# GNN levels: biases moved out of the matmuls into a broadcast add and an accumulating DMA, and column work trimmed to the real nodes

A Trainium2 kernel in raw Bass, reviewed for correctness before it was run.

## The reference

~~~python
import numpy as np
import jax
import jax.numpy as jnp
def _softmax(x, axis=-1):
    return jax.nn.softmax(x, axis=axis)
def _gelu(x):
    return jax.nn.gelu(x, approximate=True)
def _silu(x):
    return jax.nn.silu(x)
def _sigmoid(x):
    return jax.nn.sigmoid(x)
def _layernorm(x, axis=-1, eps=1e-05):
    m = jnp.mean(x, axis=axis, keepdims=True)
    v = jnp.var(x, axis=axis, keepdims=True)
    return (x - m) / jnp.sqrt(v + eps)
def _scatter_add(tgt, idx, src, axis=0):
    return tgt.at[idx].add(src)
def _segment_sum(src, seg, n):
    return jax.ops.segment_sum(src, seg, n)
kernel_name = 'mk_gnn_ffn_d1_gnn_r32_0107b0'
def setup_inputs(seed: int=0):
    np.random.seed(seed)
    _w = jnp.asarray
    def _rec_inputs():
        import jax
        import jax.numpy as jnp
        _gk = jax.random.key(seed)
        x = -8.776e-05 + 1 * jax.random.normal(jax.random.fold_in(_gk, 1), (625, 256), jnp.float32)
        src = jax.random.randint(jax.random.fold_in(_gk, 2), (20000,), 0, 625, jnp.int32)
        dst = jnp.minimum((625 * jax.random.uniform(jax.random.fold_in(_gk, 3), (20000,)) ** 2.0).astype(jnp.int32), 19999)
        _o = jnp.argsort(dst, stable=True)
        src = src[_o]
        dst = dst[_o]
        return (x, src, dst)
    x, src, dst = _rec_inputs()
    def _L0_gnn_setup():
        import jax, jax.numpy as jnp
        import numpy as np
        N = 625
        E = 10000
        DIN = 256
        DOUT = 256
        L = 3
        def _edge_conv(x, src, dst, W, b):
            xi = x[dst]
            xj = x[src]
            m = jnp.concatenate([xi, xj - xi], axis=-1) @ W + b
            s = jax.ops.segment_sum(m, dst, num_segments=N)
            cnt = jax.ops.segment_sum(jnp.ones((dst.shape[0],), m.dtype), dst, num_segments=N)
            return s / jnp.maximum(cnt, 1.0)[:, None]
        key = jax.random.key(seed)
        ks = jax.random.split(key, 4 + 2 * L)
        x = jax.random.normal(ks[0], (N, DIN), dtype=jnp.float32)
        edge_index = jax.random.randint(ks[1], (2, E), 0, N, dtype=jnp.int64)
        scale = 0.05
        inp = {'x': x, 'edge_index': edge_index}
        din = DIN
        for l in range(L):
            inp[f'W{l}'] = jax.random.normal(ks[2 + l], (2 * din, DOUT), dtype=jnp.float32) * scale
            inp[f'b{l}'] = jnp.zeros((DOUT,), dtype=jnp.float32)
            din = DOUT
        cat_dim = DIN + L * DOUT
        inp['Wf'] = jax.random.normal(ks[2 + L], (cat_dim, DOUT), dtype=jnp.float32) * scale
        inp['bf'] = jnp.zeros((DOUT,), dtype=jnp.float32)
        return inp
    _L0_gnn_all = _L0_gnn_setup()
    _L0_gnn_in = {k: v for k, v in _L0_gnn_all.items() if k in ('W0', 'b0', 'W1', 'b1', 'W2', 'b2', 'Wf', 'bf')}
    del _L0_gnn_all
    def _L0_ffn_setup():
        import jax, jax.numpy as jnp
        import numpy as np
        B, S, D, E, H, K = (4, 128, 256, 8, 512, 2)
        key = jax.random.key(seed)
        ks = jax.random.split(key, 6)
        x = jax.random.normal(ks[0], (B, S, D), jnp.float32)
        Wg = jax.random.normal(ks[1], (D, E), jnp.float32) * 0.02
        bg = jnp.zeros((E,), jnp.float32)
        W1 = jax.random.normal(ks[2], (E, D, H), jnp.float32) * 0.02
        b1 = jnp.zeros((E, H), jnp.float32)
        W2 = jax.random.normal(ks[3], (E, H, D), jnp.float32) * 0.02
        b2 = jnp.zeros((E, D), jnp.float32)
        return {'x': x, 'Wg': Wg, 'bg': bg, 'W1': W1, 'b1': b1, 'W2': W2, 'b2': b2}
    _L0_ffn_all = _L0_ffn_setup()
    _L0_ffn_in = {k: v for k, v in _L0_ffn_all.items() if k in ('Wg', 'bg', 'W1', 'b1', 'W2', 'b2')}
    del _L0_ffn_all
    return {'x': x, 'src': src, 'dst': dst, 'L0_gnn_W0': _L0_gnn_in['W0'], 'L0_gnn_b0': _L0_gnn_in['b0'], 'L0_gnn_W1': _L0_gnn_in['W1'], 'L0_gnn_b1': _L0_gnn_in['b1'], 'L0_gnn_W2': _L0_gnn_in['W2'], 'L0_gnn_b2': _L0_gnn_in['b2'], 'L0_gnn_Wf': _L0_gnn_in['Wf'], 'L0_gnn_bf': _L0_gnn_in['bf'], 'L0_ffn_Wg': _L0_ffn_in['Wg'], 'L0_ffn_bg': _L0_ffn_in['bg'], 'L0_ffn_W1': _L0_ffn_in['W1'], 'L0_ffn_b1': _L0_ffn_in['b1'], 'L0_ffn_W2': _L0_ffn_in['W2'], 'L0_ffn_b2': _L0_ffn_in['b2']}
def reference(x, src, dst, L0_gnn_W0, L0_gnn_b0, L0_gnn_W1, L0_gnn_b1, L0_gnn_W2, L0_gnn_b2, L0_gnn_Wf, L0_gnn_bf, L0_ffn_Wg, L0_ffn_bg, L0_ffn_W1, L0_ffn_b1, L0_ffn_W2, L0_ffn_b2):
    import jax
    import jax.numpy as jnp
    def _L0_gnn_ref(x, edge_index, W0, b0, W1, b1, W2, b2, Wf, bf):
        import jax, jax.numpy as jnp
        import numpy as np
        N = 625
        E = 10000
        DIN = 256
        DOUT = 256
        L = 3
        def _edge_conv(x, src, dst, W, b):
            xi = x[dst]
            xj = x[src]
            m = jnp.concatenate([xi, xj - xi], axis=-1) @ W + b
            s = jax.ops.segment_sum(m, dst, num_segments=N)
            cnt = jax.ops.segment_sum(jnp.ones((dst.shape[0],), m.dtype), dst, num_segments=N)
            return s / jnp.maximum(cnt, 1.0)[:, None]
        src, dst = (edge_index[0], edge_index[1])
        xs = [x]
        h = x
        for W, b in ((W0, b0), (W1, b1), (W2, b2)):
            h = jax.nn.relu(_edge_conv(h, src, dst, W, b))
            xs.append(h)
        cat = jnp.concatenate(xs, axis=-1)
        return cat @ Wf + bf
    def _L0_ffn_ref(x, Wg, bg, W1, b1, W2, b2):
        import jax, jax.numpy as jnp
        import numpy as np
        B, S, D, E, H, K = (4, 128, 256, 8, 512, 2)
        Bv, Sv, Dv = x.shape
        gate_scores = x @ Wg + bg
        _, idx = jax.lax.top_k(gate_scores, K)
        mask = jax.nn.one_hot(idx, E, dtype=x.dtype).sum(axis=-2)
        xf = x.reshape(-1, Dv)
        mf = mask.reshape(-1, E)
        h = jax.nn.gelu(jnp.einsum('td,edh->teh', xf, W1) + b1[None], approximate=False)
        y = jnp.einsum('teh,ehd->ted', h, W2) + b2[None]
        out = jnp.einsum('ted,te->td', y, mf)
        return out.reshape(Bv, Sv, Dv)
    edge_index = jnp.stack([src, dst])
    x = x + _L0_gnn_ref(_layernorm(x, axis=-1), edge_index, L0_gnn_W0, L0_gnn_b0, L0_gnn_W1, L0_gnn_b1, L0_gnn_W2, L0_gnn_b2, L0_gnn_Wf, L0_gnn_bf)
    x = x + _L0_ffn_ref(_layernorm(x, axis=-1)[None], L0_ffn_Wg, L0_ffn_bg, L0_ffn_W1, L0_ffn_b1, L0_ffn_W2, L0_ffn_b2)[0]
    return x
_drawn_inputs = setup_inputs
def setup_inputs(seed=0):
    import zlib
    import numpy as np
    out = dict(_drawn_inputs(seed))
    spreads = {'L0_gnn_b0': (0.0, 0.1),
     'L0_gnn_b1': (0.0, 0.1),
     'L0_gnn_b2': (0.0, 0.1),
     'L0_gnn_bf': (0.0, 0.1),
     'L0_ffn_bg': (0.0, 0.1),
     'L0_ffn_b1': (0.0, 0.346),
     'L0_ffn_b2': (0.0, 0.1)}
    factors = {}
    for name, (base, spread) in spreads.items():
        noise = np.random.default_rng([zlib.crc32(name.encode()), seed]).standard_normal(out[name].shape)
        drawn = base * np.exp(spread * noise) if base else spread * noise
        out[name] = jnp.asarray(drawn.astype(out[name].dtype))
    for name, factor in factors.items():
        out[name] = (out[name] * factor).astype(out[name].dtype)
    return out
~~~

## The kernel before

This version passed the check below.

Parts that the change does not touch are left out, as marked.

~~~python
import concourse.bass as bass
from concourse import mybir
from contextlib import ExitStack
import numpy as np
NODES = 625
EDGES = 20000
D = 256
LEVELS = 3
EXPERTS = 8
HID = 512
EPS = 1e-5
P = 128
NT = -(-NODES // P)
NPAD = NT * P
LAST = NODES - (NT - 1) * P
KC = D // P
HC = HID // P
EP = 125
ET = EDGES // EP
EH = 2
EQ = ET // EH
assert EP * ET == EDGES and EQ * EH == ET and EQ <= P
CT = 4
UNITS = ET // CT
UNROLL = 8
RING = 4
TURNS = UNITS // UNROLL
PANES = 4
TURN_W = (9, 10, 13, 17, 19)
CHUNKS = UNROLL + 2 * (UNITS - UNROLL)
KSLOT = NT * max(TURN_W) * CT
SPLIT = 3 * P
SPLIT_CHUNK = UNROLL + 2 * (UNITS - 2 * UNROLL)
# ... lines 34 to 40 left out
def turn_of_chunk(k):
    return 0 if k < UNROLL else 1 + (k - UNROLL) // (2 * UNROLL)
WD = 36
GRING = 2
AW = NPAD + WD
MAX_PASSES = -(-NODES // WD)
LOW = 32
KEY = 1024
assert 2 * CT * EP < 4096
assert GRING * NT * WD * CT <= RING * KSLOT
WARM_GATE, WARM_ROUTE, WARM_GATHER = 6, 22, 14
ROUND = float(2 ** 30)
NOT_PICKED = 4096.0
MAX_TILES = (2 * NODES + EXPERTS * (P - 1)) // P
MAX_PAIRS = MAX_TILES // 2
SLOT_TILES = 2 * (MAX_PAIRS + 2)
SPARE = NODES
FIXED = -(-2 * NODES // P)
AHEAD = 5
assert FIXED % 4 == 2 and SPARE + P <= NPAD + P
def build(nc, x, src, dst, W, B, Wf, bf, Wg, bg, W1, b1, W2, b2, out):
    f32, f32r = mybir.dt.float32, mybir.dt.float32r
    bf16, i32, i16, u32 = mybir.dt.bfloat16, mybir.dt.int32, mybir.dt.int16, mybir.dt.uint32
    ALU = mybir.AluOpType
    ACT = mybir.ActivationFunctionType
    AX = mybir.AxisListType
    ds = bass.ds
    ctx = ExitStack()
    with ctx:
        def sb(name, shape, dt, scope=ctx):
            return scope.enter_context(nc.sbuf_tensor(name, shape, dt))
        def sem(name):
            return ctx.enter_context(nc.semaphore(name))
# ... lines 74 to 91 left out
        x2_rows = nc.dram_tensor("x2_rows", (NPAD + P, D), f32, kind="Internal").ap()
# ... lines 93 to 100 left out
        hot_key = sb("hot_key", [EP, RING * KSLOT], bf16, gnn)
        key_tables = sb("key_tables", [P, NT * sum(TURN_W) * CT], i16, gnn)
        diag = sb("diag", [P, NT, P], f32, gnn)
        w_stage = sb("w_stage", [P, 3, KC, D], f32, gnn)
        w_hi = sb("w_hi", [P, 2, KC, 3 * D], f32r, gnn)
        w_lo = sb("w_lo", [P, 2, KC, 3 * D], f32r, gnn)
        b_rows = sb("b_rows", [P, D], f32, gnn)
        b_split = sb("b_split", [P, D], f32r, gnn)
        row_pick = sb("row_pick", [P, P], f32r, gnn)
        row_mask = sb("row_mask", [P, LEVELS + 1], f32, gnn)
        b0_col = sb("b0_col", [P, KC], f32, gnn)
        a_f = sb("a_f", [P, NT, AW], f32, gnn)
        a_hi = sb("a_hi", [P, NT, AW], f32r, gnn)
        cnt_f = sb("cnt_f", [P, NPAD], f32, gnn)
        cnt_r = sb("cnt_r", [P, NPAD], f32r, gnn)
        deg_col = sb("deg_col", [P, NT], f32, gnn)
        rdeg_col = sb("rdeg_col", [P, NT], f32, gnn)
        b_level = sb("b_level", [P, LEVELS - 1, D], f32r, gnn)
        ut_hi = sb("ut_hi", [P, KC, NPAD], f32r, gnn)
        ut_lo = sb("ut_lo", [P, KC, NPAD], f32r, gnn)
        ys_hi = sb("ys_hi", [P, NT, D], f32r, gnn)
        ys_lo = sb("ys_lo", [P, NT, D], f32r, gnn)
        xn = x1_sb
        src_nat = sb("src_nat", [EQ, EH, EP], i32, gnn)
# ... lines 125 to 200 left out
        bank = [ctx.enter_context(nc.psum_tensor(f"bank{i}", [P, 512], f32)) for i in range(2)]
        cnt_ps = ctx.enter_context(nc.psum_tensor("cnt_ps", [P, 1024], f32))
        bank += [cnt_ps[:, 0:512], cnt_ps[:, 512:1024]]
        bank += [ctx.enter_context(nc.psum_tensor("bank4", [P, 512], f32))]
        g_ps = [ctx.enter_context(nc.psum_tensor(f"g_ps{i}", [P, 512], f32)) for i in range(3)]
        def g_tile(t):
            return g_ps[t // 2][:, (t % 2) * D:(t % 2) * D + D]
        dst_in = sem("dst_in")
# ... lines 209 to 214 left out
        b1_in = sem("b1_in")
        b2_in = sem("b2_in")
        consts = sem("consts")
        x_zeroed = sem("x_zeroed")
        pool_chain = sem("pool_chain")
        w_split = sem("w_split")
        b_zeroed = sem("b_zeroed")
        b_ready = sem("b_ready")
        ffn_consts = sem("ffn_consts")
        vec = sem("vec")
        edge_lo_done = sem("edge_lo_done")
        edge_hi_done = sem("edge_hi_done")
        pos_ready = sem("pos_ready")
        edge_nat_done = sem("edge_nat_done")
# ... lines 229 to 274 left out
        rdeg_ready = sem("rdeg_ready")
        b0_in = sem("b0_in")
        ut_hi_done = sem("ut_hi_done")
        ut_ready = sem("ut_ready")
        ys_done = sem("ys_done")
        ys_hi_done = sem("ys_hi_done")
        ys_ready = sem("ys_ready")
        z_done = sem("z_done")
        g_done = sem("g_done")
        x1_ready = sem("x1_ready")
        sum_ps = sem("sum_ps")
        xc_t_ps = sem("xc_t_ps")
        xc_t_ready = sem("xc_t_ready")
# ... lines 288 to 314 left out
        block = ctx.enter_context(nc.Block())
        x_rows = x[0:(NT - 1) * P, :].rearrange("(t p) d -> p t d", p=P)
        HALVES = [(0, 3 * P), (3 * P, NPAD)]
        Z_OUT = [(h, c) for h in range(2) for c in range(KC)]
        def part(i):
            (h, c) = Z_OUT[i]
            return slice(*HALVES[h]), c
        def xn_bank(i):
            (a, b) = HALVES[Z_OUT[i][0]]
            return (bank[2], bank[3], bank[4], g_ps[0])[i][:, 0:b - a]
        def z_bank(i):
            return bank[i][:, 0:HALVES[Z_OUT[i][0]][1] - HALVES[Z_OUT[i][0]][0]]
        def own0_bank(i):
            (a, b) = HALVES[Z_OUT[i][0]]
            return (g_ps[0], bank[4])[i % 2][:, 0:b - a]
        def ys_bank(l, t):
            return bank[(4, 2, 3, 2, 3)[t] if l == 0 else (4, 2, 3)[t % 3]][:, 0:D]
        COLS = [slice(0, SPLIT), slice(SPLIT, NPAD)]
        def gather_ps(h):
            return (bank[0], g_ps[1])[h][:, 0:D].rearrange("p (k s) -> p k s", k=KC)
        def pairs(eng):
# ... lines 336 to 377 left out
        def _(sp):
# ... lines 379 to 384 left out
            sp.dma_start(dst_nat[:], dst.rearrange("(q j e) -> q j e", j=EH, e=EP)).then_inc(dst_in, 16)
            sp.dma_start(src_nat[:], src.rearrange("(q j e) -> q j e", j=EH, e=EP)).then_inc(src_in, 16)
            sp.wait_ge(x_zeroed, 1)
            sp.dma_start(x_sb[:, 0:NT - 1, :], x_rows).then_inc(x_in, 16)
            sp.dma_start(x_sb[0:LAST, NT - 1, :], x[(NT - 1) * P:NODES, :]).then_inc(x_in, 16)
            load_weights(0)
            sp.wait_ge(b_zeroed, 1)
            for i, b in enumerate(B + [bf]):
                for row in (i, LOW + i):
                    sp.dma_start(b_rows[row:row + 1, :], b.unsqueeze(0)).then_inc(small_in, 16)
            sp.dma_start(b0_col[:], B[0].rearrange("(k p) -> p k", k=KC), allow_slow_non_contiguous=True)\
                .then_inc(b0_in, 16)
            sp.dma_start(wg_sb[:], Wg.rearrange("(k p) e -> p k e", k=KC)).then_inc(ffn_w_in, 16)
            sp.dma_start(bg_bc[:], bg.partition_broadcast(P)).then_inc(ffn_w_in, 16)
            for e in range(EXPERTS):
                sp.dma_start(w1_sb[:, e, :, :], W1[e].rearrange("(k p) h -> p k h", k=KC)).then_inc(ffn_w_in, 16)
                sp.dma_start(w2_sb[:, e, :, :], W2[e].rearrange("(k p) d -> p k d", k=HC)).then_inc(ffn_w_in, 16)
            for l in range(1, LEVELS + 1):
                sp.wait_ge(w_split, l)
                load_weights(l)
                if l == 2:
                    sp.wait_ge(g_added, 1)
                    sp.wait_ge(ut_ready, 4)
                    sp.wait_ge(consts, 9)
                    for e in range(EXPERTS):
                        sp.dma_start(b1_bc[:, e, :], b1[e].partition_broadcast(P)).then_inc(b1_in, 16)
                    sp.dma_start(b2_bc[:], b2.rearrange("e d -> (e d)").partition_broadcast(P)
                                 .rearrange("p (e d) -> p e d", e=EXPERTS)).then_inc(b2_in, 16)
            sp.wait_ge(x1_ready, NT)
            sp.dma_start(out[0:(NT - 1) * P, :].rearrange("(t p) d -> p t d", p=P), x1_sb[:, 0:NT - 1, :])\
                .then_inc(x1_stored, 16)
            sp.dma_start(out[(NT - 1) * P:NODES, :], x1_sb[0:LAST, NT - 1, :]).then_inc(x1_stored, 16)
            sp.dma_start(out[SPARE:, :], x1_sb[:, 0, :]).then_inc(x1_stored, 16)
            sp.wait_ge(x2_f_done, NT)
            sp.dma_start(x2_rows[0:NPAD, :].rearrange("(t p) d -> p t d", p=P), x2_f[:]).then_inc(x2_stored, 16)
            sp.dma_start(x2_rows[NPAD:, :], x2_f[:, 0, :]).then_inc(x2_stored, 16)
            sp.wait_ge(experts_ready, 2)
            more = pairs(sp)
# ... lines 423 to 428 left out
        def _(pool):
            n = [0]
            def chain(ins):
                n[0] += 1
                ins.then_inc(pool_chain, 1)
                pool.wait_ge(pool_chain, n[0])
            pool.memset(x_sb[:, NT - 1, :], 0.0).then_inc(x_zeroed, 1)
            chain(pool.memset(ident[:], 0.0))
            pool.affine_select(out=ident[:], in_=ident[:], compare_op=ALU.not_equal, fill=1.0, base=0,
                               pattern=[[-1, P]], channel_multiplier=1).then_inc(consts, 1)
            pool.iota(count_lo[:], pattern=[[1, P]], base=0, channel_multiplier=0,
                      allow_small_or_imprecise_dtypes=True).then_inc(consts, 1)
            pool.iota(count_key[:], pattern=[[KEY, NT], [1, max(TURN_W)]], base=0, channel_multiplier=0,
                      allow_small_or_imprecise_dtypes=True).then_inc(consts, 1)
            pool.memset(ones_sq[:].bitcast(f32), 1.0).then_inc(consts, 1)
            pool.memset(b_rows[:], 0.0).then_inc(b_zeroed, 1)
            pool.memset(base_floor[:, 0:SPLIT_CHUNK], 0.0)
            pool.memset(base_floor[:, SPLIT_CHUNK:], float(SPLIT))
            for g, w in enumerate(TURN_W):
                last = pool.memset(limit[:, chunks_before(g * UNROLL):chunks_before((g + 1) * UNROLL)], float(w))
            last.then_inc(consts, 1)
            pool.memset(ones_bf[:], 1.0).then_inc(consts, 1)
            pool.iota(steps[:], pattern=[[WD, MAX_PASSES]], base=0, channel_multiplier=0,
                      allow_small_or_imprecise_dtypes=True).then_inc(consts, 1)
            pool.wait_ge(edge_hi_done, 1)
            pool.memset(a_f[:], 0.0).then_inc(a_zeroed, 1)
            chain(pool.memset(tri_bf[:], 0.0))
            pool.affine_select(out=tri_bf[:], in_=tri_bf[:], compare_op=ALU.is_ge, fill=1.0, base=0,
                               pattern=[[-1, P]], channel_multiplier=1).then_inc(consts, 1)
            pool.wait_ge(consts, 1)
            chain(pool.tensor_tensor(row_mask[:], ident[:, 0:LEVELS + 1], ident[:, LOW:LOW + LEVELS + 1], ALU.add))
            pool.tensor_copy(row_pick[:], row_mask[:, LEVELS:].broadcast_to((P, P))).then_inc(b_ready, 1)
            pool.wait_ge(var_ready, 1)
            pool.wait_ge(rstd_rough, 1)
            chain(pool.tensor_tensor(newton[:], rstd[:], rstd[:], ALU.mult))
            chain(pool.tensor_tensor(newton[:], newton[:], var_eps[:], ALU.mult))
            chain(pool.tensor_scalar(newton[:], newton[:], -0.5, 1.5, ALU.mult, ALU.add))
            chain(pool.tensor_tensor(rstd[:], rstd[:], newton[:], ALU.mult))
            chain(pool.tensor_tensor(shift[:], mv[:, :, 0], rstd[:], ALU.mult))
            pool.tensor_scalar(shift[:], shift[:], -1.0, None, ALU.mult).then_inc(rstd_ready, 1)
            pool.wait_ge(small_in, 16 * 2 * (LEVELS + 1))
            chain(pool.tensor_copy(b_split[:], b_rows[:]))
            pool.tensor_tensor(b_split[LOW:2 * LOW, :], b_rows[LOW:2 * LOW, :], b_split[LOW:2 * LOW, :].bitcast(f32),
                               ALU.subtract).then_inc(b_ready, 1)
            pool.wait_ge(b_ready, 2)
            for l in range(1, LEVELS):
                pool.tensor_tensor(b_level[:, l - 1, :], b_split[:].bitcast(f32),
                                   row_mask[:, l:l + 1].broadcast_to((P, D)), ALU.mult).then_inc(b_ready, 1)
            def split_weights(l):
                r = l % 2
                pool.wait_ge(w_in[l], 32 if l < LEVELS else 16)
                if l >= 2:
                    pool.wait_ge(z_done, 4 * (l - 1))
                    pool.wait_ge(g_added, l - 1)
# ... lines 483 to 486 left out
                for i, part in parts:
                    pool.tensor_copy(w_hi[:, r, :, i * D:(i + 1) * D], part).then_inc(pool_chain, 1)
                    n[0] += 1
                pool.wait_ge(pool_chain, n[0])
# ... lines 491 to 498 left out
            pool.wait_ge(max_read, 2)
            pool.wait_ge(consts, 5)
            lo, hi = span_bc[0:1, 0, :], span_bc[0:1, 1, :]
            chain(pool.tensor_tensor(over[:], hi, limit[:], ALU.subtract))
            chain(pool.tensor_tensor(flags[:, 0:CHUNKS], over[:], lo, ALU.subtract))
            chain(pool.tensor_tensor(flags[:, CHUNKS:2 * CHUNKS - 2], hi[:, 0:CHUNKS - 2], lo[:, 2:], ALU.subtract))
            pool.tensor_scalar(flags[:, 2 * CHUNKS - 2:], lo[:, SPLIT_CHUNK:SPLIT_CHUNK + 2], -1.0,
                               float(SPLIT - 1), ALU.mult, ALU.add).then_inc(flagged, 1)
            pool.wait_ge(a_added, 2 * NT)
            pool.iota(iota_key.rearrange("p (n w) i -> p n w i", n=NT),
                      pattern=[[KEY, NT], [1, WD], [0, CT]], base=0, channel_multiplier=0,
                      allow_small_or_imprecise_dtypes=True).then_inc(consts, 1)
            split_weights(1)
            split_weights(2)
            pool.iota(iota_pos[:], pattern=[[1, P], [0, 2 * NT]], base=0, channel_multiplier=0,
                      allow_small_or_imprecise_dtypes=True).then_inc(pos_ready, 1)
            split_weights(3)
            pool.wait_ge(x1_ready, NT)
# ... lines 517 to 575 left out
        def _(act):
            act.wait_ge(consts, 1)
            act.activation(std[:], ident[:, 0:NT], ACT.Sqrt)
            act.activation(a_hi[:, 2:, :], ident[:, 0:1].unsqueeze(2).broadcast_to((P, NT - 2, AW)), ACT.Copy,
                           scale=0.0).then_inc(a_zeroed, 1)
            def key_table(g):
                w = TURN_W[g]
                act.copy(turn_keys(g), count_key[:, :, 0:w].unsqueeze(3).broadcast_to((P, NT, w, CT)))\
                    .then_inc(tables, 1)
            act.wait_ge(consts, 2)
            act.copy(iota_lo[:], count_lo[:].unsqueeze(2).broadcast_to((P, P, CT))).then_inc(tables, 1)
            act.wait_ge(edge_lo_done, 1)
            act.copy(edge_nat[:, 0, :, :], lo_nat[:]).then_inc(edge_nat_done, 1)
            act.wait_ge(consts, 3)
            key_table(0)
            act.wait_ge(edge_t_done, 1)
            act.copy(edge_rel[:, 0, :].rearrange("p (q j) -> p q j", j=EH), edge_cols(0)).then_inc(edge_col_done, 1)
            key_table(1)
            act.wait_ge(a_zeroed, 3)
# ... lines 595 to 614 left out
            act.wait_ge(edge_col_done, 3)
            act.copy(edge_key[:].rearrange("p (q j) -> p q j", j=EH), edge_cols(1)).then_inc(edge_key_done, 1)
            act.wait_ge(var_ready, 1)
            act.activation(std[:], var_eps[:], ACT.Sqrt).then_inc(std_ready, 1)
            def xn_row(t):
                act.activation(xn[:, t, :], x_sb[:, t, :], ACT.Identity, bias=shift[:, t:t + 1], scale=rstd[:, t:t + 1])\
                    .then_inc(xn_ready, 1)
            def w_upper(i):
                act.copy(w_hi[:, 0, :, i * D:(i + 1) * D], w_stage[:, (1, 0, 2)[i], :, :]).then_inc(w_hi_done, 1)
            def ht_upper(i):
                (h, c) = Z_OUT[i]
                act.wait_ge(xn_t_done, i + 1)
                a, b = HALVES[h]
                act.copy(ht_hi[:, c, a:b], xn_bank(i)).then_inc(ht_hi_done, 1)
            def own0_out(i):
                cols, c = part(i)
                act.wait_ge(own0_ps, i + 1)
                act.activation(z0[:, c, cols], own0_bank(i), ACT.Identity, bias=b0_col[:, c:c + 1])\
                    .then_inc(own0_ready, 1)
            def ys_upper(l, t):
                act.wait_ge(ys_done, l * NT + t + 1)
                if l == 0:
                    act.copy(ys_hi[:, t, :], ys_bank(l, t)).then_inc(ys_hi_done, 1)
                else:
                    act.activation(ys_hi[:, t, :], ys_bank(l, t), ACT.Copy, scale=rdeg_col[:, t:t + 1])\
                        .then_inc(ys_hi_done, 1)
            write_chunks(1, 8, 16)
            act.wait_ge(rstd_ready, 1)
            xn_row(0)
            starts = chunk_starts(16)
            for j in range(4):
                write_pair(1, 16 + 2 * j, starts[2 * j:2 * j + 2])
# ... lines 647 to 685 left out
            def gen_write_turn(turn, g):
                for c in range(UNROLL):
                    start = gen_start(act, g * UNROLL + c)
                    act.wait_ge(gen_written, turn * UNROLL + (c + 2))
                    act.wait_ge(gen_done, turn * UNROLL + (c + 1))
                    act.copy(a_f[:, :, ds(start, WD)], gen_pane(c)).then_inc(gen_written, 1)
            act.wait_ge(meta_ready, 1)
            with act.If(general(act) > 0):
                act.sem_inc(gen_written, 2)
                act.wait_ge(gen_ready, 1)
                with act.Fori(0, pass_count(act)) as v:
                    act.wait_ge(gen_base, v + 1)
                    act.sem_inc(pass_begun, 1)
                    with act.Fori(0, TURNS) as g:
                        gen_write_turn(v * TURNS + g, g)
                act.drain().then_inc(gen_complete, 1)
            act.wait_ge(cnt_read, 1)
            act.copy(cnt_r[:], cnt_f[:]).then_inc(cnt_read, 1)
            for l in range(LEVELS):
                for i in range(4):
                    cols, c = part(i)
                    if l == 0:
                        act.wait_ge(z0_ready, i + 1)
                    else:
                        act.wait_ge(z_done, 4 * l + i + 1)
                    act.activation(ut_hi[:, c, cols], z0[:, c, cols] if l == 0 else z_bank(i), ACT.Relu)\
                        .then_inc(ut_hi_done, 1)
                if l == 0:
                    act.wait_ge(rdeg_ready, 1)
                if l < LEVELS - 1:
                    for t in range(NT):
                        ys_upper(l + 1, t)
            for i in range(NT):
                act.wait_ge(xc_t_ps, i + 1)
                act.copy(xc_t[:, :, i * P:(i + 1) * P], xc_bank(i).rearrange("p (k s) -> p k s", k=KC))\
# ... lines 721 to 735 left out
            def h_transposed(s):
                act.wait_ge(t_done, s + 1)
                act.copy(h_t[:], bank[2].rearrange("p (k s) -> p k s", k=HC)).then_inc(h_t_ready, 1)
            def x_gathered(h):
                act.wait_ge(gathered, h + 1)
                act.copy(xt[:, :, h * P:(h + 1) * P], gather_ps(h)).then_inc(xt_ready, 1)
            x_gathered(0)
            gelu(0, 0)
# ... lines 744 to 762 left out
        def _(dve):
# ... lines 764 to 769 left out
            def chain(ins):
                mark(ins)
                wait_marked()
            dve.memset(a_hi[:, 0:2, :].bitcast(f32), 0.0).then_inc(a_zeroed, 1)
            dve.wait_ge(dst_in, 16)
            chain(dve.tensor_reduce(span[:, 0:1], dst_nat[:], AX.XY, ALU.min))
            dve.wait_ge(consts, 1)
            dve.tensor_scalar(span_diag[:, 0, :], ident[0:EQ, 0:EQ], span[:, 0:1], None, ALU.mult)\
                .then_inc(span_ready, 1)
# ... lines 779 to 788 left out
            def relative_keys(t0, c0, c1):
# ... lines 790 to 793 left out
                lo = span_bc[0:EP, 0, c0:c1].unsqueeze(2).unsqueeze(3).broadcast_to((EP, c1 - c0, n_i // EH, EH))
                dve.tensor_tensor(rel, key, lo, ALU.subtract).then_inc(edge_col_done, 1)
            dve.wait_ge(span_ps, 1)
            read_span(0, ALU.min, span_read)
# ... lines 798 to 800 left out
            dve.wait_ge(span_read, 2)
            dve.wait_ge(consts, 5)
            dve.tensor_tensor(base_i[:], span_bc[0:1, 0, :], base_floor[:], ALU.max).then_inc(base_ready, 1)
            def hot_pair(b):
# ... lines 805 to 859 left out
            for i in range(4):
                (a, b), c = HALVES[Z_OUT[i][0]], Z_OUT[i][1]
                dve.wait_ge(ht_hi_done, i + 1)
                dve.tensor_tensor(ht_lo[:, c, a:b], xn_bank(i), ht_hi[:, c, a:b].bitcast(f32),
                                  ALU.subtract).then_inc(ht_ready, 1)
            dve.wait_ge(flagged, 1)
            chain(dve.tensor_reduce(meta[:], flags[:], AX.X, ALU.max))
            dve.tensor_scalar(meta_i[:], meta[:], 0.0, None, ALU.is_ge).then_inc(meta_ready, 1)
            def ys_lower(l, t):
                dve.wait_ge(ys_hi_done, l * NT + t + 1)
                if l == 0:
                    dve.tensor_tensor(ys_lo[:, t, :], ys_bank(l, t), ys_hi[:, t, :].bitcast(f32),
                                      ALU.subtract).then_inc(ys_ready, 1)
                else:
                    dve.scalar_tensor_tensor(ys_lo[:, t, :], ys_bank(l, t), rdeg_col[:, t:t + 1],
                                             ys_hi[:, t, :].bitcast(f32), ALU.mult, ALU.subtract)\
                        .then_inc(ys_ready, 1)
            def add_halves(h, ready):
                dve.wait_ge(a_written, ready)
                for u in range(NT):
                    dve.tensor_tensor(a_hi[:, u, COLS[h]], a_hi[:, u, COLS[h]].bitcast(f32), a_f[:, u, COLS[h]],
                                      ALU.add).then_inc(a_added, 1)
            hot_pair(13)
            hot_pair(14)
# ... lines 884 to 916 left out
            with dve.If(general(dve) > 0):
                for a, op in ((0, ALU.min), (1, ALU.max)):
                    dve.tensor_copy(gen_span[:, a, 0:UNROLL], span_bc[:, a, 0:UNROLL]).then_inc(gen_step, 1)
                    dve.tensor_reduce(gen_span[:, a, UNROLL:], span_bc[:, a, UNROLL:].rearrange("p (c h) -> p c h", h=2),
                                      AX.X, op).then_inc(gen_step, 1)
                dve.wait_ge(consts, 9)
                dve.wait_ge(gen_step, 4)
                dve.tensor_tensor(gen_width, gen_span[0:1, 1, :], gen_span[0:1, 0, :], ALU.subtract).then_inc(gen_step, 1)
                dve.wait_ge(gen_step, 5)
                dve.tensor_reduce(widest, gen_width, AX.X, ALU.max).then_inc(gen_step, 1)
# ... lines 927 to 930 left out
                dve.wait_ge(gen_step, 8)
                dve.memset(a_f[:], 0.0).then_inc(gen_zeroed, 1)
                dve.tensor_copy(passes_i[:], passes).then_inc(gen_ready, 1)
                dve.wait_ge(gen_zeroed, 1)
                dve.wait_ge(gen_ready, 1)
                dve.wait_ge(edge_key_done, 1)
                with dve.Fori(0, pass_count(dve)) as v:
# ... lines 938 to 944 left out
                    dve.tensor_scalar(gen_span[:, 0, :], gen_span[:, 0, :], float(WD), float(NPAD),
                                      ALU.add, ALU.min).then_inc(gen_moved, 1)
                    dve.wait_ge(gen_moved, v + 1)
            dve.wait_ge(cnt_done, 1)
            dve.tensor_copy(cnt_f[:], cnt_ps[:, 0:NPAD]).then_inc(cnt_read, 1)
            dve.wait_ge(cnt_read, 1)
            def scale_own0(i):
                cols, c = part(i)
                dve.wait_ge(own0_ready, i + 1)
                dve.tensor_tensor(z0[:, c, cols], z0[:, c, cols], cnt_f[:, cols], ALU.mult).then_inc(own0_scaled, 1)
            def add_gathered(i):
                cols, c = part(i)
                dve.wait_ge(own0_scaled, i + 1)
                dve.wait_ge(z_done, i + 1)
                dve.tensor_tensor(z0[:, c, cols], z0[:, c, cols], z_bank(i), ALU.add).then_inc(z0_ready, 1)
            def ut_lower(l, i):
                cols, c = part(i)
                dve.wait_ge(ut_hi_done, 4 * l + i + 1)
                dve.scalar_tensor_tensor(ut_lo[:, c, cols], z0[:, c, cols] if l == 0 else z_bank(i), 0.0,
                                         ut_hi[:, c, cols].bitcast(f32), ALU.max, ALU.subtract).then_inc(ut_ready, 1)
            for i in range(4):
                scale_own0(i)
# ... lines 967 to 976 left out
            ut_lower(0, 2)
            ut_lower(0, 3)
            wait_marked()
            chain(dve.tensor_scalar(deg_col[:], deg_col[:], 1.0, None, ALU.max))
            dve.reciprocal(rdeg_col[:], deg_col[:]).then_inc(rdeg_ready, 1)
            dve.wait_ge(rdeg_ready, 1)
            dve.wait_ge(g_added, 1)
            for t in range(NT):
                dve.tensor_tensor(x1_sb[:, t, :], g_tile(t), x_sb[:, t, :], ALU.add).then_inc(x_added, 1)
            for l in range(1, LEVELS):
                for t in range(NT):
                    ys_lower(l, t)
                for i in range(4):
                    ut_lower(l, i)
            dve.wait_ge(x_added, NT)
            for t in range(NT):
                same_bank = [u for u in range(NT) if u // 2 == t // 2]
                dve.wait_ge(g_done, same_bank[-1] + 1)
                dve.scalar_tensor_tensor(x1_sb[:, t, :], g_tile(t), rdeg_col[:, t:t + 1], x1_sb[:, t, :],
                                         ALU.mult, ALU.add).then_inc(x1_ready, 1)
                if t == same_bank[-1]:
                    dve.wait_ge(x1_ready, t + 1)
# ... lines 999 to 1018 left out
            mark(dve.tensor_tensor(score[:], bank[4][:, 0:NT * EXPERTS].rearrange("p (t e) -> p t e", t=NT), mean_sum[:],
                                   ALU.subtract))
            dve.tensor_scalar(rstd[:], rstd_half[:], 2.0, None, ALU.mult).then_inc(shift_ready, 1)
            dve.scalar_tensor_tensor(shift[:], mv[:, :, 0], -2.0, rstd_half[:], ALU.mult, ALU.mult).then_inc(shift_ready, 1)
            wait_marked()
            chain(dve.tensor_tensor(score[:], score[:], bias_std[:], ALU.add))
# ... lines 1025 to 1102 left out
            dve.tensor_tensor(row_in_tile[:].rearrange("p c k s t -> p c (k s) t"),
                              in_tile[:].rearrange("p k s t -> p (k s) t").unsqueeze(1).broadcast_to(parts_of),
                              row_part[:].unsqueeze(2).broadcast_to(parts_of), ALU.mult).then_inc(row_pairs_ready, 1)
            e_of = e_of + experts_of(mybir.EngineType.DVE, 2, FIXED + 1)
            dve.wait_ge(row_ps, 1)
# ... lines 1108 to 1138 left out
        def _(pe):
# ... lines 1140 to 1163 left out
            def own0_product(i):
# ... lines 1165 to 1169 left out
                last.then_inc(own0_ps, 1)
            def g_product(l, t, hi, lo, first=False):
                r, cols = l % 2, slice(t * P, (t + 1) * P)
                for k in range(KC):
# ... lines 1174 to 1204 left out
            for i, (h, c) in enumerate(Z_OUT):
                a, b = HALVES[h]
                for t in range(a // P, b // P):
                    pe.wait_ge(xn_ready, t + 1)
                    last = pe.transpose(xn_bank(i)[:, t * P - a:(t + 1) * P - a], xn[:, t, c * P:(c + 1) * P], ident[:])
                last.then_inc(xn_t_done, 1)
# ... lines 1211 to 1223 left out
            sum_pair(32)
            pe.wait_ge(ys_ready, 1)
            own0_product(1)
            pe.wait_ge(ys_ready, 2)
            ys_product(0, 3)
            sum_pair(34)
            pe.wait_ge(own0_ready, 1)
            own0_product(2)
            sum_pair(36)
            pe.wait_ge(ys_ready, 3)
            ys_product(0, 4)
            sum_pair(38)
            pe.wait_ge(own0_ready, 2)
            own0_product(3)
            def gen_sum_turn(turn, g):
                for c in range(UNROLL):
# ... lines 1240 to 1248 left out
                    pe.matmul(gen_pane(c), ident[:], a_f[:, :, ds(start, WD)], start=False, stop=True,
                              skip_group_check=True).then_inc(gen_done, 1)
            pe.wait_ge(meta_ready, 1)
            is_general = general(pe)
            with pe.If(is_general > 0):
# ... lines 1254 to 1260 left out
                pe.wait_ge(gen_complete, 1)
            pe.wait_ge(ys_ready, NT)
            parts = [slice(0, 512), slice(512, NPAD)]
            def degrees(ones, a_t):
                for u in range(NT):
                    pe.wait_ge(a_added, NT + u + 1)
# ... lines 1267 to 1274 left out
            pe.wait_ge(a_written, CHUNKS)
            def gathered_sum(i, y_parts, a_t, first):
                cols, c = part(i)
                m = slice(c * P, (c + 1) * P)
                for u in range(NT):
                    for y in y_parts:
                        step = pe.matmul(z_bank(i), y[:, u, m], a_t[:, u, cols],
                                         start=first and u == 0 and y is y_parts[0],
                                         stop=u == NT - 1 and y is y_parts[-1], skip_group_check=True)
                step.then_inc(z_done, 1)
            def own_part(l, i, bias, cnt):
                cols, c = part(i)
                m = slice(c * P, (c + 1) * P)
                pe.matmul(z_bank(i), bias[:, l - 1, m], cnt[:, cols], start=True, stop=False, skip_group_check=True)
                for k in range(KC):
                    exact3(z_bank(i), (w_hi[:, l % 2, k, D + c * P:D + (c + 1) * P],
                                       w_lo[:, l % 2, k, D + c * P:D + (c + 1) * P]),
                           (ut_hi[:, k, cols], ut_lo[:, k, cols]), False, False)
            def add_h(l):
                for t in range(NT):
                    step = g_product(l, t, ut_hi, ut_lo, l == 1)
                step.then_inc(g_added, 1)
            def level_sums(l, y_parts, a_t, bias, cnt):
                if l == 0:
                    for i in range(4):
                        if i == 2:
                            pe.wait_ge(cnt_read, 1)
                        gathered_sum(i, y_parts, a_t, True)
                else:
                    pe.wait_ge(ut_ready, 4 * (l - 1) + 2)
                    own_part(l, 0, bias, cnt)
                    own_part(l, 1, bias, cnt)
                    for t in range(NT):
                        if t == 1:
                            pe.wait_ge(ut_ready, 4 * l)
                        if t >= 3:
                            pe.wait_ge(ys_ready, l * NT + t - 2)
                        ys_product(l, t)
                    pe.wait_ge(ys_ready, l * NT + 3)
                    own_part(l, 3, bias, cnt)
                    pe.wait_ge(x_added, NT)
                    add_h(l)
                    pe.wait_ge(ys_ready, (l + 1) * NT)
                    own_part(l, 2, bias, cnt)
                    for i in range(4):
                        gathered_sum(i, y_parts, a_t, False)
            for l in range(LEVELS):
                if l:
                    pe.wait_ge(w_split, l + 1)
                if l == 1:
                    pe.wait_ge(cnt_read, 2)
                with pe.If(is_general > 0):
                    level_sums(l, [ys_hi[:].bitcast(f32), ys_lo[:].bitcast(f32)], a_f, b_level[:].bitcast(f32), cnt_f)
                with pe.Else():
                    level_sums(l, [ys_hi, ys_lo], a_hi, b_level, cnt_r)
                if l == 0:
                    pe.wait_ge(b_ready, 2 + (LEVELS - 1))
                    pe.wait_ge(own0_ready, 4)
                    for t in range(NT):
                        pe.matmul(g_tile(t), row_pick[:], b_split[:], start=t % 2 == 0, stop=False, skip_group_check=True)
                    for t in range(NT):
                        last = g_product(0, t, ht_hi, ht_lo)
                    last.then_inc(g_added, 1)
            pe.wait_ge(w_split, LEVELS + 1)
            for t in range(NT):
                if t in (0, 3):
                    pe.wait_ge(ut_ready, 4 * LEVELS - (0 if t else 2))
                g_product(LEVELS, t, ut_hi, ut_lo).then_inc(g_done, 1)
            pe.wait_ge(ffn_w_in, 16 * (2 + 2 * EXPERTS))
            for k in range(KC):
# ... lines 1345 to 1382 left out
            def gather(h):
                for t in range(NT):
                    if t in (0, 3):
                        pe.wait_ge(hot_ready, 3 if h else 1 + t // 3)
                    for k in range(KC):
                        last = pe.matmul(gather_ps(h)[:, k, :], x2_f[:, t, k * P:(k + 1) * P], hot_slot[:, h, t, :],
# ... lines 1389 to 1453 left out
_INS = ["x", "src", "dst"] + [f"L0_gnn_{n}" for n in ("W0", "b0", "W1", "b1", "W2", "b2", "Wf", "bf")] \
    + [f"L0_ffn_{n}" for n in ("Wg", "bg", "W1", "b1", "W2", "b2")]
def kernel(**inputs):
# ... lines 1457 to 1460 left out
    for name in _INS:
        a = np.ascontiguousarray(inputs[name])
        arrays[f"in_{name}"] = a
        ap[name] = nc.dram_tensor(f"in_{name}", a.shape, mybir.dt.from_np(a.dtype), kind="ExternalInput").ap()
    out = nc.dram_tensor("out_rows", (SPARE + P, D), mybir.dt.float32, kind="ExternalOutput").ap()
# ... lines 1466 to 1472 left out
~~~

## The change

The change stops spending TensorE matmuls on biases. `bf` is added to the residual rows `x_sb` by an accumulating DMA. The biases of levels 1 and 2 are added on VectorE to the neighbour product before it is summed, because a sum over edges of `y + b` already contains `cnt * b`. A new fp32 buffer `ys_f` holds that value and is then split into `ys_hi` and `ys_lo`. Column ranges of the level products shrink from 640 to `USED` = 626, and the 14 pad columns of `ut_hi` and `ut_lo` are zeroed once.

~~~diff
--- before.py
+++ after.py
@@ -11,8 +11,9 @@
 EPS = 1e-5
 P = 128
 NT = -(-NODES // P)
 NPAD = NT * P
+USED = NODES + NODES % 2
 LAST = NODES - (NT - 1) * P
 KC = D // P
 HC = HID // P
 EP = 125
@@ -43,9 +44,8 @@
 WD = 36
 GRING = 2
 AW = NPAD + WD
 MAX_PASSES = -(-NODES // WD)
-LOW = 32
 KEY = 1024
 assert 2 * CT * EP < 4096
 assert GRING * NT * WD * CT <= RING * KSLOT
 WARM_GATE, WARM_ROUTE, WARM_GATHER = 6, 22, 14
@@ -103,20 +103,16 @@
         diag = sb("diag", [P, NT, P], f32, gnn)
         w_stage = sb("w_stage", [P, 3, KC, D], f32, gnn)
         w_hi = sb("w_hi", [P, 2, KC, 3 * D], f32r, gnn)
         w_lo = sb("w_lo", [P, 2, KC, 3 * D], f32r, gnn)
-        b_rows = sb("b_rows", [P, D], f32, gnn)
-        b_split = sb("b_split", [P, D], f32r, gnn)
-        row_pick = sb("row_pick", [P, P], f32r, gnn)
-        row_mask = sb("row_mask", [P, LEVELS + 1], f32, gnn)
+        b_level = sb("b_level", [P, LEVELS - 1, D], f32, gnn)
         b0_col = sb("b0_col", [P, KC], f32, gnn)
         a_f = sb("a_f", [P, NT, AW], f32, gnn)
         a_hi = sb("a_hi", [P, NT, AW], f32r, gnn)
         cnt_f = sb("cnt_f", [P, NPAD], f32, gnn)
-        cnt_r = sb("cnt_r", [P, NPAD], f32r, gnn)
         deg_col = sb("deg_col", [P, NT], f32, gnn)
         rdeg_col = sb("rdeg_col", [P, NT], f32, gnn)
-        b_level = sb("b_level", [P, LEVELS - 1, D], f32r, gnn)
+        ys_f = sb("ys_f", [P, NT, D], f32, gnn)
         ut_hi = sb("ut_hi", [P, KC, NPAD], f32r, gnn)
         ut_lo = sb("ut_lo", [P, KC, NPAD], f32r, gnn)
         ys_hi = sb("ys_hi", [P, NT, D], f32r, gnn)
         ys_lo = sb("ys_lo", [P, NT, D], f32r, gnn)
@@ -217,10 +213,10 @@
         consts = sem("consts")
         x_zeroed = sem("x_zeroed")
         pool_chain = sem("pool_chain")
         w_split = sem("w_split")
-        b_zeroed = sem("b_zeroed")
-        b_ready = sem("b_ready")
+        bf_added = sem("bf_added")
+        u_zeroed = sem("u_zeroed")
         ffn_consts = sem("ffn_consts")
         vec = sem("vec")
         edge_lo_done = sem("edge_lo_done")
         edge_hi_done = sem("edge_hi_done")
@@ -277,8 +273,9 @@
         ut_hi_done = sem("ut_hi_done")
         ut_ready = sem("ut_ready")
         ys_done = sem("ys_done")
         ys_hi_done = sem("ys_hi_done")
+        ys_f_ready = sem("ys_f_ready")
         ys_ready = sem("ys_ready")
         z_done = sem("z_done")
         g_done = sem("g_done")
         x1_ready = sem("x1_ready")
@@ -317,17 +314,18 @@
         HALVES = [(0, 3 * P), (3 * P, NPAD)]
         Z_OUT = [(h, c) for h in range(2) for c in range(KC)]
         def part(i):
             (h, c) = Z_OUT[i]
-            return slice(*HALVES[h]), c
+            return slice(HALVES[h][0], min(HALVES[h][1], USED)), c
         def xn_bank(i):
             (a, b) = HALVES[Z_OUT[i][0]]
             return (bank[2], bank[3], bank[4], g_ps[0])[i][:, 0:b - a]
         def z_bank(i):
-            return bank[i][:, 0:HALVES[Z_OUT[i][0]][1] - HALVES[Z_OUT[i][0]][0]]
+            cols, _ = part(i)
+            return bank[i][:, 0:cols.stop - cols.start]
         def own0_bank(i):
-            (a, b) = HALVES[Z_OUT[i][0]]
-            return (g_ps[0], bank[4])[i % 2][:, 0:b - a]
+            cols, _ = part(i)
+            return (g_ps[0], bank[4])[i % 2][:, 0:cols.stop - cols.start]
         def ys_bank(l, t):
             return bank[(4, 2, 3, 2, 3)[t] if l == 0 else (4, 2, 3)[t % 3]][:, 0:D]
         COLS = [slice(0, SPLIT), slice(SPLIT, NPAD)]
         def gather_ps(h):
@@ -387,12 +385,10 @@
             sp.wait_ge(x_zeroed, 1)
             sp.dma_start(x_sb[:, 0:NT - 1, :], x_rows).then_inc(x_in, 16)
             sp.dma_start(x_sb[0:LAST, NT - 1, :], x[(NT - 1) * P:NODES, :]).then_inc(x_in, 16)
             load_weights(0)
-            sp.wait_ge(b_zeroed, 1)
-            for i, b in enumerate(B + [bf]):
-                for row in (i, LOW + i):
-                    sp.dma_start(b_rows[row:row + 1, :], b.unsqueeze(0)).then_inc(small_in, 16)
+            for l in range(1, LEVELS):
+                sp.dma_start(b_level[:, l - 1, :], B[l].partition_broadcast(P)).then_inc(small_in, 16)
             sp.dma_start(b0_col[:], B[0].rearrange("(k p) -> p k", k=KC), allow_slow_non_contiguous=True)\
                 .then_inc(b0_in, 16)
             sp.dma_start(wg_sb[:], Wg.rearrange("(k p) e -> p k e", k=KC)).then_inc(ffn_w_in, 16)
             sp.dma_start(bg_bc[:], bg.partition_broadcast(P)).then_inc(ffn_w_in, 16)
@@ -440,9 +436,8 @@
                       allow_small_or_imprecise_dtypes=True).then_inc(consts, 1)
             pool.iota(count_key[:], pattern=[[KEY, NT], [1, max(TURN_W)]], base=0, channel_multiplier=0,
                       allow_small_or_imprecise_dtypes=True).then_inc(consts, 1)
             pool.memset(ones_sq[:].bitcast(f32), 1.0).then_inc(consts, 1)
-            pool.memset(b_rows[:], 0.0).then_inc(b_zeroed, 1)
             pool.memset(base_floor[:, 0:SPLIT_CHUNK], 0.0)
             pool.memset(base_floor[:, SPLIT_CHUNK:], float(SPLIT))
             for g, w in enumerate(TURN_W):
                 last = pool.memset(limit[:, chunks_before(g * UNROLL):chunks_before((g + 1) * UNROLL)], float(w))
@@ -454,27 +449,18 @@
             pool.memset(a_f[:], 0.0).then_inc(a_zeroed, 1)
             chain(pool.memset(tri_bf[:], 0.0))
             pool.affine_select(out=tri_bf[:], in_=tri_bf[:], compare_op=ALU.is_ge, fill=1.0, base=0,
                                pattern=[[-1, P]], channel_multiplier=1).then_inc(consts, 1)
-            pool.wait_ge(consts, 1)
-            chain(pool.tensor_tensor(row_mask[:], ident[:, 0:LEVELS + 1], ident[:, LOW:LOW + LEVELS + 1], ALU.add))
-            pool.tensor_copy(row_pick[:], row_mask[:, LEVELS:].broadcast_to((P, P))).then_inc(b_ready, 1)
+            pool.memset(ut_hi[:, :, USED:].bitcast(f32), 0.0).then_inc(u_zeroed, 1)
+            pool.memset(ut_lo[:, :, USED:].bitcast(f32), 0.0).then_inc(u_zeroed, 1)
             pool.wait_ge(var_ready, 1)
             pool.wait_ge(rstd_rough, 1)
             chain(pool.tensor_tensor(newton[:], rstd[:], rstd[:], ALU.mult))
             chain(pool.tensor_tensor(newton[:], newton[:], var_eps[:], ALU.mult))
             chain(pool.tensor_scalar(newton[:], newton[:], -0.5, 1.5, ALU.mult, ALU.add))
             chain(pool.tensor_tensor(rstd[:], rstd[:], newton[:], ALU.mult))
             chain(pool.tensor_tensor(shift[:], mv[:, :, 0], rstd[:], ALU.mult))
             pool.tensor_scalar(shift[:], shift[:], -1.0, None, ALU.mult).then_inc(rstd_ready, 1)
-            pool.wait_ge(small_in, 16 * 2 * (LEVELS + 1))
-            chain(pool.tensor_copy(b_split[:], b_rows[:]))
-            pool.tensor_tensor(b_split[LOW:2 * LOW, :], b_rows[LOW:2 * LOW, :], b_split[LOW:2 * LOW, :].bitcast(f32),
-                               ALU.subtract).then_inc(b_ready, 1)
-            pool.wait_ge(b_ready, 2)
-            for l in range(1, LEVELS):
-                pool.tensor_tensor(b_level[:, l - 1, :], b_split[:].bitcast(f32),
-                                   row_mask[:, l:l + 1].broadcast_to((P, D)), ALU.mult).then_inc(b_ready, 1)
             def split_weights(l):
                 r = l % 2
                 pool.wait_ge(w_in[l], 32 if l < LEVELS else 16)
                 if l >= 2:
@@ -503,8 +489,11 @@
             chain(pool.tensor_tensor(flags[:, 0:CHUNKS], over[:], lo, ALU.subtract))
             chain(pool.tensor_tensor(flags[:, CHUNKS:2 * CHUNKS - 2], hi[:, 0:CHUNKS - 2], lo[:, 2:], ALU.subtract))
             pool.tensor_scalar(flags[:, 2 * CHUNKS - 2:], lo[:, SPLIT_CHUNK:SPLIT_CHUNK + 2], -1.0,
                                float(SPLIT - 1), ALU.mult, ALU.add).then_inc(flagged, 1)
+            pool.wait_ge(xn_ready, NT)
+            pool.dma_start(x_sb[:], bf.unsqueeze(0).unsqueeze(0).broadcast_to((P, NT, D)), accum_op=ALU.add)\
+                .then_inc(bf_added, 16)
             pool.wait_ge(a_added, 2 * NT)
             pool.iota(iota_key.rearrange("p (n w) i -> p n w i", n=NT),
                       pattern=[[KEY, NT], [1, WD], [0, CT]], base=0, channel_multiplier=0,
                       allow_small_or_imprecise_dtypes=True).then_inc(consts, 1)
@@ -631,14 +620,14 @@
                 act.wait_ge(own0_ps, i + 1)
                 act.activation(z0[:, c, cols], own0_bank(i), ACT.Identity, bias=b0_col[:, c:c + 1])\
                     .then_inc(own0_ready, 1)
             def ys_upper(l, t):
-                act.wait_ge(ys_done, l * NT + t + 1)
-                if l == 0:
-                    act.copy(ys_hi[:, t, :], ys_bank(l, t)).then_inc(ys_hi_done, 1)
-                else:
-                    act.activation(ys_hi[:, t, :], ys_bank(l, t), ACT.Copy, scale=rdeg_col[:, t:t + 1])\
-                        .then_inc(ys_hi_done, 1)
+                if l:
+                    act.wait_ge(ys_f_ready, (l - 1) * NT + t + 1)
+                    act.copy(ys_hi[:, t, :], ys_f[:, t, :]).then_inc(ys_hi_done, 1)
+                    return
+                act.wait_ge(ys_done, t + 1)
+                act.copy(ys_hi[:, t, :], ys_bank(l, t)).then_inc(ys_hi_done, 1)
             write_chunks(1, 8, 16)
             act.wait_ge(rstd_ready, 1)
             xn_row(0)
             starts = chunk_starts(16)
@@ -698,10 +687,8 @@
                     act.sem_inc(pass_begun, 1)
                     with act.Fori(0, TURNS) as g:
                         gen_write_turn(v * TURNS + g, g)
                 act.drain().then_inc(gen_complete, 1)
-            act.wait_ge(cnt_read, 1)
-            act.copy(cnt_r[:], cnt_f[:]).then_inc(cnt_read, 1)
             for l in range(LEVELS):
                 for i in range(4):
                     cols, c = part(i)
                     if l == 0:
@@ -709,10 +696,8 @@
                     else:
                         act.wait_ge(z_done, 4 * l + i + 1)
                     act.activation(ut_hi[:, c, cols], z0[:, c, cols] if l == 0 else z_bank(i), ACT.Relu)\
                         .then_inc(ut_hi_done, 1)
-                if l == 0:
-                    act.wait_ge(rdeg_ready, 1)
                 if l < LEVELS - 1:
                     for t in range(NT):
                         ys_upper(l + 1, t)
             for i in range(NT):
@@ -870,11 +855,14 @@
                 if l == 0:
                     dve.tensor_tensor(ys_lo[:, t, :], ys_bank(l, t), ys_hi[:, t, :].bitcast(f32),
                                       ALU.subtract).then_inc(ys_ready, 1)
                 else:
-                    dve.scalar_tensor_tensor(ys_lo[:, t, :], ys_bank(l, t), rdeg_col[:, t:t + 1],
-                                             ys_hi[:, t, :].bitcast(f32), ALU.mult, ALU.subtract)\
+                    dve.tensor_tensor(ys_lo[:, t, :], ys_f[:, t, :], ys_hi[:, t, :].bitcast(f32), ALU.subtract)\
                         .then_inc(ys_ready, 1)
+            def ys_full(l, t):
+                dve.wait_ge(ys_done, l * NT + t + 1)
+                dve.scalar_tensor_tensor(ys_f[:, t, :], ys_bank(l, t), rdeg_col[:, t:t + 1], b_level[:, l - 1, :],
+                                         ALU.mult, ALU.add).then_inc(ys_f_ready, 1)
             def add_halves(h, ready):
                 dve.wait_ge(a_written, ready)
                 for u in range(NT):
                     dve.tensor_tensor(a_hi[:, u, COLS[h]], a_hi[:, u, COLS[h]].bitcast(f32), a_f[:, u, COLS[h]],
@@ -979,14 +967,21 @@
             wait_marked()
             chain(dve.tensor_scalar(deg_col[:], deg_col[:], 1.0, None, ALU.max))
             dve.reciprocal(rdeg_col[:], deg_col[:]).then_inc(rdeg_ready, 1)
             dve.wait_ge(rdeg_ready, 1)
+            dve.wait_ge(bf_added, 16)
+            dve.wait_ge(small_in, 16 * (LEVELS - 1))
             dve.wait_ge(g_added, 1)
             for t in range(NT):
                 dve.tensor_tensor(x1_sb[:, t, :], g_tile(t), x_sb[:, t, :], ALU.add).then_inc(x_added, 1)
             for l in range(1, LEVELS):
                 for t in range(NT):
-                    ys_lower(l, t)
+                    ys_full(l, t)
+                    if t:
+                        dve.wait_ge(ys_f_ready, (l - 1) * NT + t)
+                        ys_lower(l, t - 1)
+                dve.wait_ge(ys_f_ready, l * NT)
+                ys_lower(l, NT - 1)
                 for i in range(4):
                     ut_lower(l, i)
             dve.wait_ge(x_added, NT)
             for t in range(NT):
@@ -1281,60 +1276,55 @@
                         step = pe.matmul(z_bank(i), y[:, u, m], a_t[:, u, cols],
                                          start=first and u == 0 and y is y_parts[0],
                                          stop=u == NT - 1 and y is y_parts[-1], skip_group_check=True)
                 step.then_inc(z_done, 1)
-            def own_part(l, i, bias, cnt):
+            def own_part(l, i):
                 cols, c = part(i)
-                m = slice(c * P, (c + 1) * P)
-                pe.matmul(z_bank(i), bias[:, l - 1, m], cnt[:, cols], start=True, stop=False, skip_group_check=True)
                 for k in range(KC):
                     exact3(z_bank(i), (w_hi[:, l % 2, k, D + c * P:D + (c + 1) * P],
                                        w_lo[:, l % 2, k, D + c * P:D + (c + 1) * P]),
-                           (ut_hi[:, k, cols], ut_lo[:, k, cols]), False, False)
+                           (ut_hi[:, k, cols], ut_lo[:, k, cols]), k == 0, False)
             def add_h(l):
                 for t in range(NT):
                     step = g_product(l, t, ut_hi, ut_lo, l == 1)
                 step.then_inc(g_added, 1)
-            def level_sums(l, y_parts, a_t, bias, cnt):
+            def level_sums(l, y_parts, a_t):
                 if l == 0:
                     for i in range(4):
                         if i == 2:
                             pe.wait_ge(cnt_read, 1)
                         gathered_sum(i, y_parts, a_t, True)
                 else:
                     pe.wait_ge(ut_ready, 4 * (l - 1) + 2)
-                    own_part(l, 0, bias, cnt)
-                    own_part(l, 1, bias, cnt)
+                    own_part(l, 0)
+                    own_part(l, 1)
                     for t in range(NT):
                         if t == 1:
                             pe.wait_ge(ut_ready, 4 * l)
                         if t >= 3:
-                            pe.wait_ge(ys_ready, l * NT + t - 2)
+                            pe.wait_ge(ys_f_ready, (l - 1) * NT + t - 2)
                         ys_product(l, t)
-                    pe.wait_ge(ys_ready, l * NT + 3)
-                    own_part(l, 3, bias, cnt)
+                    pe.wait_ge(ys_f_ready, (l - 1) * NT + 3)
+                    own_part(l, 3)
                     pe.wait_ge(x_added, NT)
                     add_h(l)
+                    pe.wait_ge(ys_f_ready, l * NT)
+                    own_part(l, 2)
                     pe.wait_ge(ys_ready, (l + 1) * NT)
-                    own_part(l, 2, bias, cnt)
                     for i in range(4):
                         gathered_sum(i, y_parts, a_t, False)
             for l in range(LEVELS):
                 if l:
                     pe.wait_ge(w_split, l + 1)
-                if l == 1:
-                    pe.wait_ge(cnt_read, 2)
                 with pe.If(is_general > 0):
-                    level_sums(l, [ys_hi[:].bitcast(f32), ys_lo[:].bitcast(f32)], a_f, b_level[:].bitcast(f32), cnt_f)
+                    level_sums(l, [ys_hi[:].bitcast(f32), ys_lo[:].bitcast(f32)], a_f)
                 with pe.Else():
-                    level_sums(l, [ys_hi, ys_lo], a_hi, b_level, cnt_r)
+                    level_sums(l, [ys_hi, ys_lo], a_hi)
                 if l == 0:
-                    pe.wait_ge(b_ready, 2 + (LEVELS - 1))
+                    pe.wait_ge(u_zeroed, 2)
                     pe.wait_ge(own0_ready, 4)
                     for t in range(NT):
-                        pe.matmul(g_tile(t), row_pick[:], b_split[:], start=t % 2 == 0, stop=False, skip_group_check=True)
-                    for t in range(NT):
-                        last = g_product(0, t, ht_hi, ht_lo)
+                        last = g_product(0, t, ht_hi, ht_lo, True)
                     last.then_inc(g_added, 1)
             pe.wait_ge(w_split, LEVELS + 1)
             for t in range(NT):
                 if t in (0, 3):
~~~

## The check

The check is the build for the chip, then a run in the instruction-level simulator with its race detector on. The run must end, and the outputs must be finite and agree with the reference within bounds. The ways it can end:

A. it passes
B. a data race: two accesses to the same memory (SBUF, PSUM or DRAM) that nothing orders, a PSUM bank conflict among them
C. a semaphore race: a wait that different increments can meet, or an increment or clear that is not ordered with a wait and can change what the wait sees
D. deadlock or hang: instructions wait on each other for ever, whether the build finds the cycle, the simulator stops, or the run times out
E. NaN or inf turns up in an output or on the way
F. wrong values: finite, but they differ from the reference by more than the check allows
G. a read of memory that was never written or still holds another tile's data, or an access out of bounds
H. the build refuses the kernel: no space, an operand or instruction that the hardware rules do not allow, or a check of the builder such as low-precision accumulation
I. the chip stops the program with an error

## The review, before the run

**Algebra.** Column sums of the adjacency are `cnt`, so gathering `ys*rdeg + b` gives the old sum plus `cnt*b`. Level 0 still gets `b0` through `b0_col`. `bf` reaches x1 through `x_sb` instead of `row_pick`. Rounding changes only at fp32 level.

**Accumulating DMA into `x_sb`.**
- It is issued from Pool, the queue the Trainium skill's "DMA: Bandwidth & Descriptors" requires for accumulation. Each destination element is named once; only the source repeats.
- Earlier readers are the statistics, ordered by Pool's `var_ready` wait, and the five `xn_row` activations, ordered by `pool.wait_ge(xn_ready, NT)`.
- The next visible reader is the x1 add, after `dve.wait_ge(bf_added, 16)`.
- `flagged` is signalled before the new wait, and the xn rows need only earlier Pool work. No cycle appears.

**`b_level`.** Two DMAs give 32 on `small_in`, and DVE waits `16 * (LEVELS - 1)` = 32 before the first `ys_full`. The old total of 128 covered exactly the removed DMAs, so no other increment is likely.

**`ys_f` handshake.**
- `ys_full(l, t)` brings `ys_f_ready` to `(l-1)*5 + t + 1`, and ACT waits for that number.
- DVE waits `(l-1)*5 + t` before `ys_lower(l, t-1)`, and `l*5` before the last. Both name the right producer.
- Level 2 overwrites `ys_f[:, t]` after `ys_lower(1, t)` has waited for ACT's `ys_hi_done`. PE's `ys_ready >= 10` also comes before the level 2 `ys_done`.
- `ys_hi` and `ys_lo` are overwritten only behind `ys_done`, hence after the previous level's gathers. ACT inherits that order through DVE.

**PSUM banks at levels 1 and 2.** The order is banks 4, 2, 3, 4, 2, and only DVE reads them now.
- t=3 waits for `ys_full(l,0)` and t=4 for `ys_full(l,1)`.
- `own_part(l,3)` on bank 3 waits for count +3, and `own_part(l,2)` on bank 2 waits for `l*NT`.
- Gathers still wait for `ys_ready (l+1)*NT`.
- DVE order full0, full1, lower0, full2 and so on never needs a product that PE holds behind a later DVE step.

**Accumulation start.** The bias matmul used to open each group. Now `exact3(..., k == 0, False)` opens it, and `g_product(0, ..., True)` opens the g tiles. Level 1 already used `first` on the same paired banks. The bodies of `exact3` and `g_product` are not shown. A start on every matmul of `exact3`, or on an odd tile, would lose sums.

**Trimmed columns.**
- The second half is 384:626, 242 columns and even. Column 625 has zero degree and stays 0.
- `z0` beyond 626 is unwritten, but the visible users take `part(i)`.
- `ys_product` and `g_product` at t=4 read `ut` 512:640. The pad is zeroed by two memsets, and `pe.wait_ge(u_zeroed, 2)` stands before level 1.
- The strided memset is disjoint from the ACT and DVE writes. An f32r buffer cleared through a bitcast already exists (`a_hi`).
- Pad rows of `ys_f` are 0*1 + b, finite, and meet zero adjacency rows.
- `xn_bank` and `ht_*` keep full width. The hidden `own0_product` must take its columns from `part(i)`, or shapes would differ.

**Removed waits.** `cnt_read` now reaches 1, and the remaining visible PE and DVE waits ask for 1. ACT no longer reads `rdeg_col`. PE's `b_ready` wait guarded only removed buffers and `b_level`, which PE no longer reads.

**Layout.** Removed buffers total 5136 bytes per partition against 5120 added, so space is not at risk. Buffers before `b_rows` do not move. The waits before the early `b1_bc` and `b2_bc` loads match buffers that die early, which fits an overlay of that unmoved front. `rdeg_col` moves by about 3 KB and is still live at the x1 tail. A hidden FFN buffer over it is possible but unlikely.

The least trusted place is the start handling inside the unseen `exact3` and `g_product`, followed by the shifted overlay.

Chances: A 83%, B 5%, C 1%, D 2%, E 1%, F 3%, G 2%, H 3%, I 0%.

Forecast: A.

## The result

The version passed the check. It also gave the right result on a Trainium2 chip.

## Why

No run with a part left out is shown. The single pass and the correct chip result confirm the version as a whole. The reasons below come from the printed lines, and every "would have" is not run.

**Bias through the gather.** `ys_full` forms `ys * rdeg + b` with `b_level[:, l - 1, :]`. A destination's sum over its edges then contains `cnt * b`, which is what the removed matmul of `bias` with `cnt` added. `bf` must not be multiplied by `rdeg_col`. It enters through `x_sb`, and the x1 add copies `x_sb` plus the level 0 tiles into `x1_sb`. The later form, `scalar_tensor_tensor(x1_sb[:, t, :], g_tile(t), rdeg_col[:, t:t + 1], x1_sb[:, t, :], ...)`, scales only the tile.

**Accumulating DMA.** `pool.wait_ge(xn_ready, NT)` puts it after all five `xn_row` reads of `x_sb`. `dve.wait_ge(bf_added, 16)` puts it before the x1 add. Without the first wait, the DMA could change `x_sb` while ScalarE reads it. `rstd_ready`, which the `xn_row` calls need, is signalled earlier in Pool's own code, so that need closes no cycle.

**`ys_f` and its counts.** `ys_full(l, t)` raises `ys_f_ready` to `(l-1)*5 + t + 1`. ScalarE waits for exactly that number. VectorE waits for `(l-1)*5 + t` before `ys_lower(l, t - 1)`, and for `l*5` before the last one. The gathers still wait for `ys_ready`, which counts `ys_lower`. Had they been moved to `ys_f_ready` like their neighbours, they could have read `ys_hi` and `ys_lo` before the split.

**Banks.** At levels 1 and 2 the products use banks 4, 2, 3, 4, 2.
- `ys_product(l, 3)` waits for count +1, which is the read of t=0 from bank 4.
- `ys_product(l, 4)` waits for count +2, which is the read of t=1 from bank 2.
- `own_part(l, 3)` writes bank 3 after count +3.
- `own_part(l, 2)` writes bank 2 after `pe.wait_ge(ys_f_ready, l * NT)`, so after t=4 was read. A wait one lower would have left that read unordered.

**Opening the groups.** With the bias matmul gone, `k == 0` opens each `own_part` group and `True` opens the level 0 tiles. The Trainium skill's "PSUM — Partial Sum Buffer" says a start clears written-bits over the whole bank in the quadrants written, but not data. Each z group has its bank to itself when it opens. Of the g tiles, 0 to 3 share banks in pairs and tile 4 has a bank to itself. A start on every product inside `exact3` would have dropped partial sums.

**Trimmed columns.** `part(i)` for the second half now ends at 626, while the t=4 products of `ut_hi` and `ut_lo` still span 512:640. Pool's two memsets cover 626:640, and `pe.wait_ge(u_zeroed, 2)` stands before level 1. Without the memsets those products would have read memory that was never written.

**Constants by DMA.** Two loads of `b_level` give 32 on `small_in`, and VectorE waits for 32. A wait for 16 could have been met before both loads had landed.

**Not settled.** Which branch of `pe.If(is_general > 0)` ran is not shown. Hence the pass does not show that both the fp32 and the f32r form of `level_sums` work. The bodies of `exact3` and `g_product`, and the buffer overlay, are confirmed only through the result.

## On a chip

A simulator pass does not show that an accumulating DMA lands correctly on silicon: the Trainium skill's "DMA: Bandwidth & Descriptors" says nothing holds the destination bytes between its read and its write, so `x_sb` depends on waits: those on `xn_ready` and `bf_added`, and the unprinted ones behind the loads counted by `x_in`. Here the chip run also gave the right result, which agrees with this for the branch and inputs that ran, though one right result does not rule out a race.

## The review in hindsight

The forecast of A was right. The steps that decided it were the counts on `ys_f_ready` and the walk through banks 4, 2, 3, 4, 2, each tied to a wait, together with closing the uninitialised pad columns by `u_zeroed`.

One statement was too strong: "A start on every matmul of `exact3`, or on an odd tile, would lose sums." At level 0 an odd-tile start at the head of its group would clear the written-bits of the even tile, whose sum is already complete, and its data would stay. VectorE then reads it out in the x1 add, and `add_h(1)` opens the tiles again with `l == 1`. The danger of an odd-tile start lies at level 1, where levels 2 and 3 still add onto the tiles, and that call was there before the change.

The review also did not note that one run may exercise only one arm of `is_general`.

## What to carry to other kernels

When the matmul that opened an accumulation group is removed, find which matmul opens it now, and check that its start does not clear the written-bits of another unfinished group in the same bank and quadrants. When a reader's role moves to a new buffer, recheck each wait separately: bank reuse follows every read out of PSUM, while the consumers of the final operands follow the last write of those operands. When written column ranges shrink, look for readers that still take whole tiles, and require a write of the rest that is ordered before them.
